# Expert row loads and their ordering waits move from the sync engine's queue to the scalar engine's queue

A Trainium2 kernel in raw Bass, reviewed for correctness before it was run.

## The reference

~~~python
import numpy as np
import jax
import jax.numpy as jnp
def _softmax(x, axis=-1):
    return jax.nn.softmax(x, axis=axis)
def _gelu(x):
    return jax.nn.gelu(x, approximate=True)
def _silu(x):
    return jax.nn.silu(x)
def _sigmoid(x):
    return jax.nn.sigmoid(x)
def _layernorm(x, axis=-1, eps=1e-05):
    m = jnp.mean(x, axis=axis, keepdims=True)
    v = jnp.var(x, axis=axis, keepdims=True)
    return (x - m) / jnp.sqrt(v + eps)
def _scatter_add(tgt, idx, src, axis=0):
    return tgt.at[idx].add(src)
def _segment_sum(src, seg, n):
    return jax.ops.segment_sum(src, seg, n)
kernel_name = 'mk_decoder_preln_d1_seqx_r4_d7d0c3'
def setup_inputs(seed: int=0):
    np.random.seed(seed)
    _w = jnp.asarray
    def _rec_inputs():
        import jax
        import jax.numpy as jnp
        _rk = jax.random.key(seed)
        x = -0.0003929 + 0.9999 * jax.random.normal(jax.random.fold_in(_rk, 1), (16, 256, 256), jnp.float32)
        _lenS = 256 - jax.random.randint(jax.random.fold_in(_rk, 7), (16,), 0, max(1, 256 // 4) + 1, jnp.int32)
        _lenS2 = 256 - jax.random.randint(jax.random.fold_in(_rk, 8), (16,), 0, max(1, 256 // 4) + 1, jnp.int32)
        _ctx_1024P = jax.random.normal(jax.random.fold_in(_rk, 11), (16, 16, 256), jnp.float32)
        _ctx_1024c = jax.random.dirichlet(jax.random.fold_in(_rk, 511), 0.3 * jnp.ones((16,), jnp.float32), (16, 256))
        _ctx_1024t = jnp.einsum('bsk,bkd->bsd', _ctx_1024c, _ctx_1024P)
        _ctx_1024t = _ctx_1024t * jax.lax.rsqrt(jnp.mean(jnp.square(_ctx_1024t)) + 1e-12) * 0.953939
        ctx_1024 = 2.81802e-05 + 1.00001 * (_ctx_1024t + 0.3 * jax.random.normal(jax.random.fold_in(_rk, 611), (16, 256, 256), jnp.float32))
        return (x, ctx_1024)
    x, ctx_1024 = _rec_inputs()
    def _L0_attn_setup():
        import jax, jax.numpy as jnp
        import numpy as np
        from functools import partial
        LN_EPS = 1000000.0
        FEAT_EPS = 1e-06
        def _layernorm(x, gamma, beta):
            mu = jnp.mean(x, axis=-1, keepdims=True)
            var = jnp.var(x, axis=-1, keepdims=True)
            return gamma * (x - mu) / jnp.sqrt(var + LN_EPS) + beta
        def _phi(x, omega):
            m = omega.shape[0]
            proj = jnp.einsum('bhsd,md->bhsm', x, omega)
            z = proj - 0.5 * jnp.sum(x * x, axis=-1, keepdims=True)
            z = z - jnp.max(z, axis=-1, keepdims=True)
            return jnp.exp(z) / jnp.sqrt(jnp.asarray(m, x.dtype)) + FEAT_EPS
        def _forward(batch, Wq, Wk, Wv, Wo, omega, W1, b1, W2, b2, gamma, beta):
            B, S, D = batch.shape
            M, dh = omega.shape
            H = D // dh
            scale = dh ** (-0.25)
            def heads(W):
                return (batch @ W).reshape(B, S, H, dh).transpose(0, 2, 1, 3)
            q = heads(Wq) * scale
            k = heads(Wk) * scale
            v = heads(Wv)
            qp = _phi(q, omega)
            kp = _phi(k, omega)
            qs = qp.transpose(2, 0, 1, 3)
            ks = kp.transpose(2, 0, 1, 3)
            vs = v.transpose(2, 0, 1, 3)
            def step(carry, qkv):
                S_kv, s_k = carry
                qt, kt, vt = qkv
                S_kv = S_kv + kt[..., :, None] * vt[..., None, :]
                s_k = s_k + kt
                num = jnp.einsum('bhm,bhmd->bhd', qt, S_kv)
                den = jnp.einsum('bhm,bhm->bh', qt, s_k)
                return ((S_kv, s_k), num / (den[..., None] + FEAT_EPS))
            carry0 = (jnp.zeros((B, H, M, dh), batch.dtype), jnp.zeros((B, H, M), batch.dtype))
            _, outs = jax.lax.scan(step, carry0, (qs, ks, vs))
            attn = outs.transpose(1, 0, 2, 3).reshape(B, S, D) @ Wo
            h = _layernorm(batch + attn, gamma, beta)
            out = jnp.maximum(h @ W1 + b1, 0.0) @ W2 + b2
            return out
        key = jax.random.key(seed)
        ks = jax.random.split(key, 8)
        B, S, D, H, dh, M, DFF = (4, 256, 256, 16, 64, 128, 1024)
        w = 0.02
        return {'batch': jax.random.normal(ks[0], (B, S, D), jnp.float32), 'Wq': jax.random.normal(ks[1], (D, D), jnp.float32) * w, 'Wk': jax.random.normal(ks[2], (D, D), jnp.float32) * w, 'Wv': jax.random.normal(ks[3], (D, D), jnp.float32) * w, 'Wo': jax.random.normal(ks[4], (D, D), jnp.float32) * w, 'omega': jax.random.normal(ks[5], (M, dh), jnp.float32), 'W1': jax.random.normal(ks[6], (D, DFF), jnp.float32) * w, 'b1': jnp.zeros((DFF,), jnp.float32), 'W2': jax.random.normal(ks[7], (DFF, D), jnp.float32) * w, 'b2': jnp.zeros((D,), jnp.float32), 'gamma': jnp.ones((D,), jnp.float32), 'beta': jnp.zeros((D,), jnp.float32)}
    _L0_attn_all = _L0_attn_setup()
    _L0_attn_in = {k: v for k, v in _L0_attn_all.items() if k in ('Wq', 'Wk', 'Wv', 'Wo', 'omega', 'W1', 'b1', 'W2', 'b2', 'gamma', 'beta')}
    del _L0_attn_all
    def _L0_xattn_setup():
        import jax, jax.numpy as jnp
        import numpy as np
        DIM = 256
        key = jax.random.key(seed)
        ks = jax.random.split(key, 9)
        B, S, D = (8, 512, DIM)
        inv = 1.0 / np.sqrt(D)
        return {'image_emb': jax.random.normal(ks[0], (B, S, D), dtype=jnp.float32), 'text_emb': jax.random.normal(ks[1], (B, S, D), dtype=jnp.float32), 'edge_index': jax.random.randint(ks[2], (2, 16), 0, 512, dtype=jnp.int64), 'Wq': jax.random.normal(ks[3], (D, D), dtype=jnp.float32) * inv, 'bq': jnp.zeros((D,), dtype=jnp.float32), 'Wk': jax.random.normal(ks[4], (D, D), dtype=jnp.float32) * inv, 'bk': jnp.zeros((D,), dtype=jnp.float32), 'Wv': jax.random.normal(ks[5], (D, D), dtype=jnp.float32) * inv, 'bv': jnp.zeros((D,), dtype=jnp.float32)}
    _L0_xattn_all = _L0_xattn_setup()
    _L0_xattn_in = {k: v for k, v in _L0_xattn_all.items() if k in ('edge_index', 'Wq', 'bq', 'Wk', 'bk', 'Wv', 'bv')}
    del _L0_xattn_all
    def _L0_ffn_setup():
        import jax, jax.numpy as jnp
        import numpy as np
        E = 16
        K = 2
        DIM = 256
        INTER = 176
        B, S = (4, 256)
        key = jax.random.key(seed)
        ks = jax.random.split(key, 5)
        x = jax.random.normal(ks[0], (B, S, DIM), dtype=jnp.float32)
        Wg = jax.random.normal(ks[1], (E, DIM), dtype=jnp.float32) * 0.02
        W1 = jax.random.normal(ks[2], (E, DIM, INTER), dtype=jnp.float32) * 0.02
        W3 = jax.random.normal(ks[3], (E, DIM, INTER), dtype=jnp.float32) * 0.02
        W2 = jax.random.normal(ks[4], (E, INTER, DIM), dtype=jnp.float32) * 0.02
        return {'x': x, 'Wg': Wg, 'W1': W1, 'W2': W2, 'W3': W3}
    _L0_ffn_all = _L0_ffn_setup()
    _L0_ffn_in = {k: v for k, v in _L0_ffn_all.items() if k in ('Wg', 'W1', 'W2', 'W3')}
    del _L0_ffn_all
    return {'x': x, 'ctx_1024': ctx_1024, 'L0_attn_Wq': _L0_attn_in['Wq'], 'L0_attn_Wk': _L0_attn_in['Wk'], 'L0_attn_Wv': _L0_attn_in['Wv'], 'L0_attn_Wo': _L0_attn_in['Wo'], 'L0_attn_omega': _L0_attn_in['omega'], 'L0_attn_W1': _L0_attn_in['W1'], 'L0_attn_b1': _L0_attn_in['b1'], 'L0_attn_W2': _L0_attn_in['W2'], 'L0_attn_b2': _L0_attn_in['b2'], 'L0_attn_gamma': _L0_attn_in['gamma'], 'L0_attn_beta': _L0_attn_in['beta'], 'L0_xattn_edge_index': _L0_xattn_in['edge_index'], 'L0_xattn_Wq': _L0_xattn_in['Wq'], 'L0_xattn_bq': _L0_xattn_in['bq'], 'L0_xattn_Wk': _L0_xattn_in['Wk'], 'L0_xattn_bk': _L0_xattn_in['bk'], 'L0_xattn_Wv': _L0_xattn_in['Wv'], 'L0_xattn_bv': _L0_xattn_in['bv'], 'L0_ffn_Wg': _L0_ffn_in['Wg'], 'L0_ffn_W1': _L0_ffn_in['W1'], 'L0_ffn_W2': _L0_ffn_in['W2'], 'L0_ffn_W3': _L0_ffn_in['W3']}
def reference(x, ctx_1024, L0_attn_Wq, L0_attn_Wk, L0_attn_Wv, L0_attn_Wo, L0_attn_omega, L0_attn_W1, L0_attn_b1, L0_attn_W2, L0_attn_b2, L0_attn_gamma, L0_attn_beta, L0_xattn_edge_index, L0_xattn_Wq, L0_xattn_bq, L0_xattn_Wk, L0_xattn_bk, L0_xattn_Wv, L0_xattn_bv, L0_ffn_Wg, L0_ffn_W1, L0_ffn_W2, L0_ffn_W3):
    import jax
    import jax.numpy as jnp
    def _L0_attn_ref(batch, Wq, Wk, Wv, Wo, omega, W1, b1, W2, b2, gamma, beta):
        import jax, jax.numpy as jnp
        import numpy as np
        from functools import partial
        LN_EPS = 1000000.0
        FEAT_EPS = 1e-06
        def _layernorm(x, gamma, beta):
            mu = jnp.mean(x, axis=-1, keepdims=True)
            var = jnp.var(x, axis=-1, keepdims=True)
            return gamma * (x - mu) / jnp.sqrt(var + LN_EPS) + beta
        def _phi(x, omega):
            m = omega.shape[0]
            proj = jnp.einsum('bhsd,md->bhsm', x, omega)
            z = proj - 0.5 * jnp.sum(x * x, axis=-1, keepdims=True)
            z = z - jnp.max(z, axis=-1, keepdims=True)
            return jnp.exp(z) / jnp.sqrt(jnp.asarray(m, x.dtype)) + FEAT_EPS
        def _forward(batch, Wq, Wk, Wv, Wo, omega, W1, b1, W2, b2, gamma, beta):
            B, S, D = batch.shape
            M, dh = omega.shape
            H = D // dh
            scale = dh ** (-0.25)
            def heads(W):
                return (batch @ W).reshape(B, S, H, dh).transpose(0, 2, 1, 3)
            q = heads(Wq) * scale
            k = heads(Wk) * scale
            v = heads(Wv)
            qp = _phi(q, omega)
            kp = _phi(k, omega)
            qs = qp.transpose(2, 0, 1, 3)
            ks = kp.transpose(2, 0, 1, 3)
            vs = v.transpose(2, 0, 1, 3)
            def step(carry, qkv):
                S_kv, s_k = carry
                qt, kt, vt = qkv
                S_kv = S_kv + kt[..., :, None] * vt[..., None, :]
                s_k = s_k + kt
                num = jnp.einsum('bhm,bhmd->bhd', qt, S_kv)
                den = jnp.einsum('bhm,bhm->bh', qt, s_k)
                return ((S_kv, s_k), num / (den[..., None] + FEAT_EPS))
            carry0 = (jnp.zeros((B, H, M, dh), batch.dtype), jnp.zeros((B, H, M), batch.dtype))
            _, outs = jax.lax.scan(step, carry0, (qs, ks, vs))
            attn = outs.transpose(1, 0, 2, 3).reshape(B, S, D) @ Wo
            h = _layernorm(batch + attn, gamma, beta)
            out = jnp.maximum(h @ W1 + b1, 0.0) @ W2 + b2
            return out
        return _forward(batch, Wq, Wk, Wv, Wo, omega, W1, b1, W2, b2, gamma, beta)
    def _L0_xattn_ref(image_emb, text_emb, edge_index, Wq, bq, Wk, bk, Wv, bv):
        import jax, jax.numpy as jnp
        import numpy as np
        DIM = 256
        D = image_emb.shape[-1]
        scale = D ** (-0.5)
        q = jnp.einsum('bsd,ed->bse', image_emb, Wq) + bq
        k = jnp.einsum('bsd,ed->bse', text_emb, Wk) + bk
        v = jnp.einsum('bsd,ed->bse', text_emb, Wv) + bv
        scores = jnp.einsum('bqd,bkd->bqk', q, k) * scale
        probs = jax.nn.softmax(scores, axis=-1)
        attended = jnp.einsum('bqk,bkd->bqd', probs, v)
        return attended
    def _L0_ffn_ref(x, Wg, W1, W2, W3):
        import jax, jax.numpy as jnp
        import numpy as np
        E = 16
        K = 2
        DIM = 256
        INTER = 176
        B, S = (4, 256)
        Bb, Ss, D = x.shape
        xf = x.reshape(-1, D)
        logits = xf @ Wg.T
        probs = jax.nn.softmax(logits, axis=-1)
        topw, topi = jax.lax.top_k(probs, K)
        topw = topw / topw.sum(axis=-1, keepdims=True)
        gates = (jax.nn.one_hot(topi, E, dtype=xf.dtype) * topw[..., None]).sum(axis=1)
        out = jnp.zeros_like(xf)
        for e in range(E):
            h = jax.nn.silu(xf @ W1[e]) * (xf @ W3[e])
            out = out + gates[:, e:e + 1] * (h @ W2[e])
        return out.reshape(Bb, Ss, D)
    x = x + _L0_attn_ref(_layernorm(x, axis=-1), L0_attn_Wq, L0_attn_Wk, L0_attn_Wv, L0_attn_Wo, L0_attn_omega, L0_attn_W1, L0_attn_b1, L0_attn_W2, L0_attn_b2, L0_attn_gamma, L0_attn_beta)
    x = x + _L0_xattn_ref(_layernorm(x, axis=-1), ctx_1024, L0_xattn_edge_index, L0_xattn_Wq, L0_xattn_bq, L0_xattn_Wk, L0_xattn_bk, L0_xattn_Wv, L0_xattn_bv)
    x = x + _L0_ffn_ref(_layernorm(x, axis=-1), L0_ffn_Wg, L0_ffn_W1, L0_ffn_W2, L0_ffn_W3)
    return x
_drawn_inputs = setup_inputs
def setup_inputs(seed=0):
    import zlib
    import numpy as np
    out = dict(_drawn_inputs(seed))
    spreads = {'L0_attn_b1': (0.0, 0.1),
     'L0_attn_b2': (0.0, 0.1),
     'L0_attn_gamma': (1.0, 0.6),
     'L0_attn_beta': (0.0, 0.647),
     'L0_xattn_bq': (0.0, 0.397),
     'L0_xattn_bk': (0.0, 0.8),
     'L0_xattn_bv': (0.0, 0.1)}
    factors = {'L0_attn_Wq': 8.0,
     'L0_attn_Wk': 8.0,
     'L0_attn_Wv': 8.0,
     'L0_attn_Wo': 8.0,
     'L0_attn_omega': 8.0,
     'L0_attn_W1': 4.915,
     'L0_ffn_Wg': 6.964,
     'L0_ffn_W1': 6.56,
     'L0_ffn_W2': 6.5,
     'L0_ffn_W3': 6.524}
    for name, (base, spread) in spreads.items():
        noise = np.random.default_rng([zlib.crc32(name.encode()), seed]).standard_normal(out[name].shape)
        drawn = base * np.exp(spread * noise) if base else spread * noise
        out[name] = jnp.asarray(drawn.astype(out[name].dtype))
    for name, factor in factors.items():
        out[name] = (out[name] * factor).astype(out[name].dtype)
    return out
~~~

## The kernel before

This version passed the check below.

Parts that the change does not touch are left out, as marked.

~~~python
from contextlib import ExitStack
import concourse.bass as bass
from concourse import mybir
F32 = mybir.dt.float32
F32R = mybir.dt.float32r
I32 = mybir.dt.int32
BF16 = mybir.dt.bfloat16
ALU = mybir.AluOpType
ACT = mybir.ActivationFunctionType
AX_X = mybir.AxisListType.X
P = 128
LN_EPS = 1e-5
ATTN_LN_EPS = 1e6
FEAT_EPS = 1e-6
def decoder(nc, x, ctxT, WqT, WkT, Wv, Wo, omegaT, W1, b1, W2, b2, gamma, beta,
            xWqT, xbq, xWkT, xbk, xWvT, xbv, WgT, E1, E3, E2, out):
    NSEQ, S, D = x.shape
    DC = D // P
    TS = S // P
    NT = NSEQ * TS
    DH, M = omegaT.shape
    H = D // DH
    FF = W1.shape[1]
    FC = FF // P
    NE = WgT.shape[1]
    INTER = E1.shape[2]
    IR = INTER - P
    LO = 64
    TOPK = 2
    SLOT_TILES = NT * TOPK + NE
    NASSIGN = NT * P * TOPK
    SCORE_SCALE = float(D) ** -0.5
    PHI_SCALE = float(M) ** -0.5
    PROJ_SCALE = float(DH) ** -0.25
    V1W = DH + 1
    ATW = S + P
    assert DC == 2 and TS == 2 and H * P == 512 and M == P and FC == 8
    assert SLOT_TILES <= P and SLOT_TILES % 16 == 0 and IR <= LO and LO + IR <= P
    RW = D + 16
    EXPERT_ROWS = NT * P
    ROW_TILES = NE * NT + 1
    row_dram = nc.dram_tensor("expert_rows", (ROW_TILES * P, RW), F32, kind="Internal").ap()
    row_tiles = row_dram.rearrange("(t p) w -> p t w", p=P)
    row_bands = row_dram[0:NE * EXPERT_ROWS, :].rearrange("(e k p q) w -> p k e (q w)", e=NE, k=NSEQ, p=P)
    sum_dram = nc.dram_tensor("row_sums", (NT * P + SLOT_TILES * P, D), F32, kind="Internal").ap()
    x_v = x.rearrange("b (t p) d -> p (b t) d", p=P)
    ctx_v = ctxT.rearrange("b (c p) s -> p b c s", p=P)
    GB = 8
    ADDING = 3
    DUMP = SLOT_TILES * P
    sum_v = sum_dram[DUMP:DUMP + NT * P, :].rearrange("(t p) d -> p t d", p=P)
    COPIES = 16
    sum_parts = sum_dram[DUMP:DUMP + NT * P, :].rearrange("(n p q) d -> n p (q d)", n=COPIES, p=P)
    out_parts = out.rearrange("b s d -> (b s) d").rearrange("(n p q) d -> n p (q d)", n=COPIES, p=P)
    with ExitStack() as stack:
        def sb(name, shape, dt=F32):
            return stack.enter_context(nc.sbuf_tensor(name, shape, dt))
        def sem(name):
            return stack.enter_context(nc.semaphore(name))
        X = sb("X", [P, NT, D])
# ... lines 61 to 87 left out
        oh = sb("oh", [P, TS, NE], BF16)
        hot = sb("hot", [P, TOPK, TS, NE])
        best, pick = sb("best", [P, TOPK, TS]), sb("pick", [P, TOPK, TS])
        counts = sb("counts", [P, 2 * TS, NE])
        carry = sb("carry", [P, TS, NE])
        sums = sb("sums", [P, TOPK, TS, NE])
        place_i = sb("place_i", [P, 2, TOPK, TS], I32)
        stat = sb("stat", [P, 4, TS, 6])
        mv = sb("mv", [P, 4, TS, 2])
# ... lines 97 to 111 left out
        silu_first = sb("silu_first", [P, 1])
        tile_i = sb("tile_i", [1, SLOT_TILES], I32)
        expert_i = sb("expert_i", [1, SLOT_TILES], I32)
        round_of = sb("round_of", [1, SLOT_TILES])
# ... lines 116 to 119 left out
        def sb1(name, shape, dt=F32, scope=early_scope):
            return scope.enter_context(nc.sbuf_tensor(name, shape, dt))
# ... lines 122 to 156 left out
        v1 = relu_v1[:, 4 * S:].rearrange("p (t h d) -> p t h d", t=TS, h=H)
        assert TS * TOPK * RW <= 4 * S + TS * H * V1W
        rows_last = relu_v1[:, 0:TS * TOPK * RW].rearrange("p (t j w) -> p t j w", t=TS, j=TOPK)
        aT = phi[:, :, :, :].rearrange("p g h m -> p (g h m)")[:, 0:H * ATW].rearrange("p (h s) -> p h s", h=H)
        early_scope.close()
        QE = NE // 4
# ... lines 163 to 174 left out
        PER = 16 // GB
        xg = carve(GB * RW).rearrange("p (u w) -> p u w", u=GB)
        yg = carve(GB * D).rearrange("p (u d) -> p u d", u=GB)
        xgT = carve(2 * D).rearrange("p (u c s) -> p u c s", u=2, c=DC)
# ... lines 179 to 182 left out
        ps = stack.enter_context(nc.psum_tensor("ps", [P, 8, 512], F32))
# ... lines 184 to 224 left out
        routed = sem("routed")
        (zeros_ready, zeroed, oh_ready, rank_ps, counts_ready, hot_used, place_ready, placed,
         gap_ready, egap_ready, row_ready, expert_ps, plan_ready) = (sem(n) for n in (
             "zeros_ready", "zeroed", "oh_ready", "rank_ps", "counts_ready", "hot_used",
             "place_ready", "placed", "gap_ready", "egap_ready", "row_ready", "expert_ps", "plan_ready"))
        sidx_ready = sem("sidx_ready")
        rows_loaded = [sem(f"rows_loaded{u}") for u in range(GB)]
        scattered = [sem(f"scattered{u}") for u in range(GB)]
        xgT_ps, xgT_ready, e13_ps, silu_ready, hid_ready = (sem(n) for n in (
            "xgT_ps", "xgT_ready", "e13_ps", "silu_ready", "hid_ready"))
        hidT_ps, hidT_hi, hidT_ready, e2_ps, yg_ready = (sem(n) for n in (
            "hidT_ps", "hidT_hi_ready", "hidT_ready", "e2_ps", "yg_ready"))
        x2_stored, gates_ready, may_add, out_stored = (sem(n) for n in (
            "x2_stored", "gates_ready", "may_add", "out_stored"))
        held = sem("held")
        N_CONST = 19
        N_ATTN_SPLIT = 6
        N_DVE_SPLIT = N_ATTN_SPLIT + 6
        N_POOL_SPLIT = 3
        def hold(eng, s, value):
            eng.wait_ge(s, value)
            eng.sem_inc(held)
# ... lines 247 to 255 left out
        def in_groups(step, eng, begin=None):
# ... lines 257 to 265 left out
            for u in range(GB):
                step(SLOT_TILES - GB + u, u, True)
        def first(n):
            return isinstance(n, int) and n == 0
        def tiles_of(seq):
            return bass.ds(seq * TS, TS)
        block = stack.enter_context(nc.Block())
        @block.sync
        def _(sp):
            def load(dst, src, s):
                sp.dma_start(dst, src).then_inc(s, 16)
            def load_x(n):
                if not first(n):
                    sp.wait_ge(x_loaded, n * 16)
                sp.dma_start(X[:, tiles_of(n), :], x_v[:, tiles_of(n), :]).then_inc(x_loaded, 16)
# ... lines 281 to 293 left out
            load(raw_xq[:, :, :], xWqT.rearrange("(c p) n -> p c n", p=P), cross_loaded)
            load(raw_xk[:, :, :], xWkT.rearrange("(c p) n -> p c n", p=P), cross_loaded)
            load(raw_xv[:, :, :], xWvT.rearrange("(c p) n -> p c n", p=P), cross_loaded)
            load(bq_sb[:, :], xbq, cross_loaded)
            load(bk_sb[:, :], xbk, cross_loaded)
            load(bv_sb[:, :], xbv.partition_broadcast(P), cross_loaded)
            load(wg_sb[:, :, :], WgT.rearrange("(c p) n -> p c n", p=P), cross_loaded)
            load(ctx_raw, ctx_v[:, 0, :, :], ctx_loaded)
            sp.wait_ge(zeros_ready, 1)
            sp.dma_start(row_tiles[:, ROW_TILES - 1, :], zero_rows[:, 0:RW]).then_inc(zeroed, 16)
            def clear_band(k):
                hold(sp, zeroed, (k + 1) * 16)
                sp.dma_start(row_bands[:, bass.ds(k, 1), :, :].rearrange("p k e w -> p (k e) w"),
                             zero_rows[:, :].unsqueeze(1).broadcast_to([P, NE, TS * RW])).then_inc(zeroed, 16)
            def load_experts_up():
                sp.wait_ge(wo_ps, NSEQ)
                for c in range(DC):
                    for n, w in enumerate((E1, E3)):
                        load(e13_sb[:, c, :, n * INTER:(n + 1) * INTER],
                             w[:, c * P:(c + 1) * P, :].rearrange("e p i -> p e i"), em_loaded)
            def load_experts_down():
                sp.wait_ge(w2_ps, NSEQ)
                load(e2a[1].bitcast(F32), E2[:, 0:P, :].rearrange("e p d -> p e d"), e2_loaded)
                sp.wait_ge(e2b_zero, 1)
                for lo in (0, LO):
                    load(e2b[lo:lo + IR].bitcast(F32), E2[:, P:INTER, :].rearrange("e p d -> p e d"), e2_loaded)
            def turn(i, a, f, b, r, nxt):
                last_ffn = isinstance(i, int) and i == NSEQ
                if last_ffn:
                    load_experts_up()
                if nxt is not None:
                    load_x(nxt)
                if a is not None:
                    clear_band(a)
                if b is not None:
                    if not (isinstance(b, int) and b == NSEQ - 1):
                        sp.wait_ge(ctx_ready, b + 1)
                        sp.dma_start(ctx_raw, ctx_v[:, bass.ds(b + 1, 1), :, :]
                                     .rearrange("p b c s -> p (b c) s")).then_inc(ctx_loaded, 16)
                    if last_ffn:
                        load_experts_down()
                    sp.wait_ge(x2_ready, b + 1)
                    sp.dma_start(sum_v[:, tiles_of(b), :], X[:, tiles_of(b), :]).then_inc(x2_stored, 16)
            in_turns(sp, turn)
            sp.wait_ge(x2_stored, 16 * NSEQ)
            sp.wait_ge(zeroed, 16 * (NSEQ + 1))
            sp.wait_ge(plan_ready, 1)
            sp.wait_ge(placed, NSEQ * 16 * TOPK * TS)
            def load_rows(s, u):
                tile = sp.value_load(tile_i[0:1, bass.ds(s, 1)], min_val=0, max_val=ROW_TILES - 1)
                if not (isinstance(s, int) and s < GB):
                    hold(sp, sidx_ready, s - (GB - 1))
                    hold(sp, yg_ready, s - (GB - 1))
                sp.dma_start(xg[:, u, :], row_tiles[:, bass.ds(tile, 1), :].rearrange("p t w -> p (t w)"))\
                    .then_inc(rows_loaded[u], 16)
            def rows_added(s, u):
                return (s - u) * PER + 16 * 2
            def slot_tiles(s, u, last):
                early = s if isinstance(s, int) and s < ADDING else ADDING
                if early == ADDING:
                    v = (u - ADDING) % GB
                    hold(sp, scattered[v], rows_added(s - ADDING, v))
                near = range(1, min(early, ADDING - 1) + 1)
                needs = [sp.value_load(added_need[0:1, k - 1, bass.ds(s, 1)], min_val=16,
                                       max_val=16 * (SLOT_TILES // GB + 1)) for k in near]
                for k, need in zip(near, needs):
                    hold(sp, scattered[(u - k) % GB], need)
                sp.sem_inc(may_add)
                if not last:
                    load_rows(s + GB, u)
            for s in range(GB):
                load_rows(s, s)
            for u in range(GB):
                sp.wait_ge(scattered[u], 16)
            in_groups(slot_tiles, sp)
            for u in range(GB):
                sp.wait_ge(scattered[u], 16 * (SLOT_TILES // GB + 1))
            for n in range(0, COPIES, 2):
                sp.dma_start(out_parts[n], sum_parts[n]).then_inc(out_stored, 16)
        @block.gpsimd
        def _(pool):
            pool.memset(ones[:, :], 1.0).then_inc(blank, 1)
            pool.memset(halfneg[:, :], -0.5).then_inc(const_ready, 1)
            pool.memset(eps_ln[:, :], LN_EPS).then_inc(const_ready, 1)
            pool.memset(eps_attn[:, :], ATTN_LN_EPS).then_inc(const_ready, 1)
            pool.memset(feat_eps[:, :], FEAT_EPS).then_inc(const_ready, 1)
            pool.memset(v1[:, :, :, DH:V1W], 1.0).then_inc(const_ready, 1)
            pool.memset(mask[:, :], 1.0).then_inc(blank, 1)
            pool.wait_ge(blank, 2)
            pool.affine_select(out=ident[:, :], in_=ones[:, :], compare_op=ALU.is_equal, fill=0.0, base=0,
                               pattern=[[-1, P]], channel_multiplier=1).then_inc(const_ready, 1)
            pool.affine_select(out=before[:, :], in_=ones[:, :], compare_op=ALU.is_gt, fill=0.0, base=0,
                               pattern=[[1, P]], channel_multiplier=-1).then_inc(const_ready, 1)
            for lo in (0, S):
                pool.affine_select(out=mask[:, lo:lo + P], in_=mask[:, lo:lo + P], compare_op=ALU.is_ge, fill=0.0,
                                   base=0, pattern=[[1, P]], channel_multiplier=-1).then_inc(const_ready, 1)
            fl = {"allow_small_or_imprecise_dtypes": True}
            pool.iota(back[:, :, :], pattern=[[0, TS], [-1, NE]], base=NE, channel_multiplier=0, **fl)\
                .then_inc(const_ready, 1)
            pool.iota(part_no[:, :], pattern=[[1, 1]], base=0, channel_multiplier=1, **fl).then_inc(const_ready, 1)
            for c in (place0[:, :], carry[:, 0, :]):
                pool.iota(c, pattern=[[NT * P, NE]], base=0, channel_multiplier=0, **fl).then_inc(const_ready, 1)
            pool.iota(row_no[:, :], pattern=[[P, NT]], base=DUMP, channel_multiplier=1, **fl).then_inc(const_ready, 1)
            pool.iota(dump_no[:, :], pattern=[[P, SLOT_TILES]], base=0, channel_multiplier=1, **fl)\
                .then_inc(const_ready, 1)
            pool.iota(round_of[:, :].rearrange("p (g u) -> p g u", u=GB), pattern=[[16, SLOT_TILES // GB], [0, GB]],
                      base=16, channel_multiplier=0, **fl).then_inc(const_ready, 1)
            pool.memset(zero_rows[:, :], 0.0).then_inc(zeros_ready, 1)
            pool.memset(rows[:, :, :, D + 2:RW], 0.0).then_inc(const_ready, 1)
            pool.wait_ge(const_ready, N_CONST - 2)
            for whole, short in ((before, before_01), (ones, ones_01)):
                pool.tensor_copy(short[:, :], whole[:, :]).then_inc(const_ready, 1)
            pool.wait_ge(const_ready, N_CONST)
            def root(n, seq, eps):
                pool.wait_ge(mv_ready[n], seq + 1)
                pool.tensor_tensor(veps[:, n, :], mv[:, n, :, 1], eps[:, :], ALU.add).then_inc(veps_ready[n], 1)
                pool.wait_ge(veps_ready[n], seq + 1)
                pool.tensor_tensor(rstd[:, n, :], veps[:, n, :], halfneg[:, :], ALU.pow).then_inc(rstd_ready[n], 1)
            def add_bias(seq, row, after, done):
                hold(pool, after, seq + 1)
                xs = X[:, tiles_of(seq), :]
                pool.tensor_tensor(xs, xs, row[:, :].unsqueeze(1).broadcast_to([P, TS, D]), ALU.add).then_inc(done, 1)
            def split_ctx(seq):
                hold(pool, ctx_loaded, (seq + 1) * 16)
                pool.tensor_copy(ctx[0], ctx_raw).then_inc(ctx_hi, 1)
                hold(pool, ctx_hi, seq + 1)
                pool.tensor_tensor(ctx[1], ctx_raw, ctx[0].bitcast(F32), ALU.subtract).then_inc(ctx_ready, 1)
            RANK_STEPS = 3 + 4
            def place_rows(r):
                step = [0]
                def then(ins):
                    step[0] += 1
                    ins.then_inc(ranked, 1)
                    pool.wait_ge(ranked, r * RANK_STEPS + step[0])
                own = isinstance(r, int) and r == NSEQ - 1
                pool.wait_ge(counts_ready, r + 1)
                then(pool.tensor_tensor(carry[:, 1, :], carry[:, 0, :], counts[:, TS, :], ALU.add))
                then(pool.tensor_tensor(upto[:, :, :], carry[:, :, :], counts[:, 0:TS, :], ALU.add))
                then(pool.tensor_tensor(carry[:, 0, :], carry[:, 1, :], counts[:, TS + 1, :], ALU.add))
                for j in range(TOPK):
                    last = pool.tensor_tensor(sums[:, j, :, :], hot[:, j, :, :], upto[:, :, :], ALU.mult)
                last.then_inc(hot_used, 1)
# ... lines 436 to 440 left out
                pool.sem_inc(held)
                pool.tensor_copy(place_i[:, int(own), :, :], sums[:, :, :, 0]).then_inc(place_ready, 1)
            def keep_rows(r):
                own = isinstance(r, int) and r == NSEQ - 1
                kept = rows_last if own else rows
                if not first(r) and not own:
                    hold(pool, placed, r * 16 * TOPK * TS)
                hold(pool, xn3_ready, r + 1)
                pool.tensor_copy(kept[:, :, :, D], row_no[:, tiles_of(r)].unsqueeze(2).broadcast_to([P, TS, TOPK]))
                pool.tensor_copy(kept[:, :, :, 0:D], xn3.unsqueeze(2).broadcast_to([P, TS, TOPK, D]))\
                    .then_inc(rows_kept, 1)
            def store_rows(r):
                own = isinstance(r, int) and r == NSEQ - 1
                kept = rows_last if own else rows
                hold(pool, place_ready, r + 1)
                hold(pool, rows_kept, r + 1)
                hold(pool, gates_ready, r + 1)
                hold(pool, zeroed, (r + 2) * 16)
                for j in range(TOPK):
                    for t in range(TS):
                        pool.indirect_dma_start(row_dram, bass.IndirectOffsetOnAxis(place_i[:, int(own), j, t:t + 1], 0),
                                                kept[:, t, j, :], None).then_inc(placed, 16)
            def turn(i, a, f, b, r, nxt):
                if a is not None:
                    hold(pool, xn_ready, a + 1)
                    if not first(a):
                        hold(pool, y_ready, a)
                    pool.tensor_copy(xn, xn_next).then_inc(xn_kept, 1)
                    add_bias(a, b2_sb, xn_ready, xb2_ready)
                if first(i):
                    for c in range(2):
                        half = slice(c * FC // 2, (c + 1) * FC // 2)
# ... lines 473 to 476 left out
                    pool.tensor_tensor(xwv[1], raw_xv[:, :, :], xwv[0].bitcast(F32), ALU.subtract)\
                        .then_inc(pool_split_lo, 1)
                if isinstance(i, int) and i == 1:
                    pool.wait_ge(pool_split_lo, N_POOL_SPLIT)
                    pool.wait_ge(split_lo, N_DVE_SPLIT)
                    pool.wait_ge(b1_ps, 1)
                    split_ctx(0)
                if b is not None:
                    add_bias(b, bv_sb, xn2_ready, xbv_ready)
                    if not (isinstance(b, int) and b == NSEQ - 1):
                        hold(pool, v2_ps, b + 1)
                        pool.wait_ge(score_ps, b + 1)
                        split_ctx(b + 1)
                last_ffn = isinstance(i, int) and i == NSEQ
                last_cross = isinstance(i, int) and i == NSEQ + 1
                if r is not None:
                    keep_rows(r)
# ... lines 494 to 525 left out
            def scatter(s, u):
                hold(pool, sidx_ready, s + 1)
                hold(pool, yg_ready, s + 1)
                hold(pool, may_add, s + 1)
                pool.indirect_dma_start(sum_dram, bass.IndirectOffsetOnAxis(sidx[:, u:u + 1], 0), yg[:, u, :], None,
                                        compute_op=ALU.add).then_inc(scattered[u], 16)
            in_groups(lambda s, u, last: scatter(s, u), pool)
        @block.tensor
        def _(pe):
# ... lines 535 to 610 left out
            def turn(i, a, f, b, r, nxt):
                last_ffn = isinstance(i, int) and i == NSEQ
                last_cross = isinstance(i, int) and i == NSEQ + 1
                def project(g, w):
                    t = g % TS
# ... lines 616 to 748 left out
                if b is not None and not last_ffn:
                    turn_router_rows(b, 7)
                if first(i):
                    turn_cross_weights()
                    beta_w1(4, FC).then_inc(b1_ps, 1)
# ... lines 754 to 764 left out
                if a is not None:
                    pe.wait_ge(attnT_ready, a + 1)
                    by_token(3, attnT, wo).then_inc(wo_ps, 1)
                if first(i):
                    score_weights()
            pe.wait_ge(fuse_loaded, 16 * 3)
# ... lines 771 to 782 left out
            def expert_of(s, u, keep):
                e = expert_at.pop(u, None)
                if e is None:
                    e = nc.values_load_multi_w_load_instructions(
                        expert_i[0:1, bass.ds(s, 1)], engines=[mybir.EngineType.PE], min_val=0, max_val=NE - 1,
                        skip_runtime_bounds_check_because="VectorE limits the expert numbers to 0..NE-1")[1][0]
                if keep:
                    expert_at[u] = e
                return e
            def turn_rows(s, u):
                pe.wait_ge(rows_loaded[u], (s - u) * PER + 16)
                for c in range(DC):
                    last = pe.transpose(ps[:, u % 2, c * P:(c + 1) * P], xg[:, u, c * P:(c + 1) * P], ident[:, :])
                last.then_inc(xgT_ps, 1)
            def up(s, u):
                e = expert_of(s, u, True)
                pe.wait_ge(xgT_ready, s + 1)
                for c in range(DC):
                    last = mm(ps[:, 2 + u % 2, 0:2 * INTER], xgT[:, u % 2, c, :],
                              e13_sb[:, c, bass.ds(e, 1), :].rearrange("p e i -> p (e i)"), c == 0, c == DC - 1)
                last.then_inc(e13_ps, 1)
            def turn_hidden(s, u):
# ... lines 805 to 809 left out
            def down(s, u):
                e = expert_of(s, u, False)
                if not (isinstance(s, int) and s < 2):
                    pe.wait_ge(yg_ready, s - 1)
                pe.wait_ge(hidT_hi, s + 1)
                def part(hid_part, c, w, rows, start, stop):
                    return mm(ps[:, 6 + u % 2, 0:D], hidT[hid_part][0:rows, u % 2, c, :],
                              w[0:rows, bass.ds(e, 1), :].rearrange("p e d -> p (e d)"), start, stop)
                part(0, 0, e2a[0], P, True, False)
                part(0, 0, e2a[1], P, False, False)
# ... lines 820 to 826 left out
            def slot_tiles(s, u, last):
                if not (last and u + 2 >= GB):
                    turn_rows(s + 2, (u + 2) % GB)
                if not (last and u + 1 >= GB):
                    up(s + 1, (u + 1) % GB)
                if not first(s):
                    down(s - 1, (u - 1) % GB)
                turn_hidden(s, u)
# ... lines 835 to 837 left out
        def _(act):
# ... lines 839 to 872 left out
            def turn(i, a, f, b, r, nxt):
                last_ffn = isinstance(i, int) and i == NSEQ
                last_cross = isinstance(i, int) and i == NSEQ + 1
                last_turn = isinstance(i, int) and i == NSEQ + 2
                if a is not None:
                    act.wait_ge(v_ps, a + 1)
# ... lines 879 to 886 left out
                def hidden(g, bank_no):
                    act.wait_ge(w1_ps, f * 4 + (g + 1))
                    if g >= 2:
                        act.wait_ge(fT_ready, f * 4 + (g - 1))
                    elif not first(f):
                        act.wait_ge(fT_ready, f * 4 + (g - 1))
                    for n in range(2):
# ... lines 894 to 918 left out
                if a is not None:
                    features(1)
                if first(i):
                    act.wait_ge(cross_loaded, 16 * 7)
                    copy(xwv[0], raw_xv[:, :, :]).then_inc(split_hi, 1)
                if f is not None:
                    if first(f):
                        act.wait_ge(split_lo, N_DVE_SPLIT)
                        act.wait_ge(pool_split_lo, N_POOL_SPLIT)
# ... lines 928 to 936 left out
                def choice_counts(seq):
                    act.wait_ge(gap_ready, seq + 1)
                    act.activation(egap[:, :], gap[:, :], ACT.Exp).then_inc(egap_ready, 1)
                    if not first(seq):
                        act.wait_ge(hot_used, seq)
                    act.wait_ge(rank_ps, seq + 1)
# ... lines 943 to 957 left out
                if r is not None and not last_ffn and not last_cross:
                    choice_counts(r)
                if b is not None:
                    act.wait_ge(prT_ps, b + 1)
                    copy(prT[0], bank(7)).then_inc(prT_hi, 1)
                if last_ffn or last_cross:
                    choice_counts(r)
                if a is not None:
                    for n in range(2):
                        act.wait_ge(qpT_ps, a * 2 + (n + 1))
                        last = act.activation(qpT[:, 2 * n:2 * n + 2, :], bank(n), ACT.Identity,
                                              bias=feat_eps[:, 0:1], scale=PHI_SCALE)
                    last.then_inc(qpT_ready, 1)
                if b is not None and not last_ffn:
                    if last_cross:
                        act.wait_ge(logit_ps, b)
                    copy_router_rows(b, 7)
                if a is not None:
                    act.wait_ge(attnT_ps, a + 1)
                    copy(attnT[0], bank(2)).then_inc(attnT_hi, 1)
                if nxt is not None:
                    copy_next(nxt)
                if first(i):
                    for n, nat in enumerate((nat_q, nat_k)):
                        act.wait_ge(cross_w_ps, n + 1)
                        copy(nat, bank(6 + n)).then_inc(cross_w_ready, 1)
                    act.wait_ge(cross_w_ps, 3)
                    act.mul(xwq[0], bank(6), SCORE_SCALE).then_inc(split_hi, 1)
                if last_cross:
                    act.wait_ge(e2_loaded, 16 * 3)
                    for q in range(4):
                        e2a_first(q)
                if last_turn:
                    for q in range(2):
                        e2_rounded(q)
                    for q in range(4):
                        part = slice(q * QE, (q + 1) * QE)
                        last = copy(e2b[0:IR, part, :], e2b[0:IR, part, :].bitcast(F32))
                    last.then_inc(e2_hi, 1)
            in_turns(act, turn)
            act.activation(silu_first[:, :], feat_eps[:, :], ACT.Silu)
            for q in range(2, 4):
                act.wait_ge(e2_ready, 4 + (q - 1))
                e2_rounded(q)
            act.wait_ge(plan_ready, 1)
            def gate_half(s, u):
                if not (isinstance(s, int) and s < 2):
                    act.wait_ge(hid_ready, s - 1)
                act.wait_ge(e13_ps, s + 1)
                act.activation(silu[:, u % 2, :], ps[:, 2 + u % 2, 0:INTER], ACT.Silu).then_inc(silu_ready, 1)
            def hidden_hi(s, u):
                if not (isinstance(s, int) and s < 2):
                    act.wait_ge(e2_ps, s - 1)
                act.wait_ge(hidT_ps, s + 1)
                copy(hidT[0][:, u % 2], ps[:, 4 + u % 2, 0:2 * P].rearrange("p (c s) -> p c s", c=2))\
                    .then_inc(hidT_hi, 1)
            def rows_out(s, u):
                if not (isinstance(s, int) and s < GB):
                    act.wait_ge(scattered[u], (s - u) * PER + 16)
                act.wait_ge(e2_ps, s + 1)
                act.activation(yg[:, u, :], ps[:, 6 + u % 2, 0:D], ACT.Copy, scale=xg[:, u, D + 1:D + 2])\
                    .then_inc(yg_ready, 1)
            gate_half(0, 0)
            def slot_tiles(s, u, last):
                if not (last and u + 1 >= GB):
                    gate_half(s + 1, (u + 1) % GB)
                if not first(s):
                    rows_out(s - 1, (u - 1) % GB)
                hidden_hi(s, u)
            in_groups(slot_tiles, act)
            rows_out(SLOT_TILES - 1, GB - 1)
            for u in range(GB):
                act.wait_ge(scattered[u], 16 * (SLOT_TILES // GB + 1))
            for n in range(1, COPIES, 2):
                act.dma_start(out_parts[n], sum_parts[n]).then_inc(out_stored, 16)
            act.wait_ge(out_stored, 16 * COPIES)
        @block.vector
        def _(dve):
            def bank(n):
                return ps[:, n, :].rearrange("p (a b) -> p a b", a=2)
            def x_tile(seq, t):
                return X[:, bass.ds(seq * TS + t, 1), :].rearrange("p t d -> p (t d)")
            def ln_stats(n, seq, src):
                for t in range(TS):
                    last = dve.bn_stats(stat[:, n, t, :], src(t))
                last.then_inc(stat_ready[n], 1)
                hold(dve, stat_ready[n], seq + 1)
                for t in range(TS):
                    last = dve.bn_aggr(mv[:, n, t, :], stat[:, n, t, :])
                last.then_inc(mv_ready[n], 1)
            def ln_apply(n, seq, src, dst, done):
                dve.wait_ge(mv_ready[n], seq + 1)
                dve.wait_ge(rstd_ready[n], seq + 1)
                for t in range(TS):
                    last = dve.tensor_scalar(dst[:, t, :], src(t), mv[:, n, t, 0:1], rstd[:, n, t:t + 1],
                                             ALU.subtract, ALU.mult)
                last.then_inc(done, 1)
            def rest(dst, whole, hi, waits, value, done):
                dve.wait_ge(waits, value)
                dve.tensor_tensor(dst, whole, hi.bitcast(F32), ALU.subtract).then_inc(done, 1)
            def rest_biased(dst, whole, bias, hi, waits, value, done):
                dve.wait_ge(waits, value)
                for c in range(DC):
                    last = dve.scalar_tensor_tensor(dst[:, c, :], whole[:, c, :], bias[:, c:c + 1],
                                                    hi[:, c, :].bitcast(F32), ALU.add, ALU.subtract)
                last.then_inc(done, 1)
            dve.wait_ge(const_ready, N_CONST)
            hold(dve, x_loaded, 16)
            ln_stats(0, 0, lambda t: x_tile(0, t))
            ln_apply(0, 0, lambda t: x_tile(0, t), xn_next, xn_ready)
            def rest_next(a):
                rest(xnT[1], bank(5), xnT[0], xnT_hi, a + 1, xnT_ready)
            def rest_fused(n, w):
                for c in range(DC):
                    dve.wait_ge(split_hi, 2 + 2 * n + c + 1)
# ... lines 1073 to 1091 left out
            CHOICE_STEPS = 4 + 1 + 4
# ... lines 1093 to 1109 left out
            def gates(r):
# ... lines 1111 to 1115 left out
                then(dve.tensor_scalar(gden[:, :], egap[:, :], 1.0, None, ALU.add))
                own = isinstance(r, int) and r == NSEQ - 1
                kept = rows_last if own else rows
                if not first(r) and not own:
                    hold(dve, placed, r * 16 * TOPK * TS)
                then(dve.reciprocal(kept[:, :, 0, D + 1], gden[:, :]))
                dve.tensor_tensor(kept[:, :, 1, D + 1], kept[:, :, 0, D + 1], egap[:, :], ALU.mult)\
                    .then_inc(gates_ready, 1)
            def logits_in(b, bank_no):
                hold(dve, logit_ps, b + 1)
                dve.tensor_copy(logits[:, :, :], ps[:, bank_no, 0:TS * NE].rearrange("p (t e) -> p t e", e=NE))\
                    .then_inc(logit_ready, 1)
            def first_sum(f):
# ... lines 1129 to 1131 left out
                dve.tensor_tensor(xs, bank(4), xs, ALU.add).then_inc(x1_ready, 1)
                hold(dve, x1_ready, f + 1)
                ln_stats(2, f, lambda t: x_tile(f, t))
            def turn(i, a, f, b, r, nxt):
                last_ffn = isinstance(i, int) and i == NSEQ
                last_cross = isinstance(i, int) and i == NSEQ + 1
                def row_max(g):
                    dve.wait_ge(proj_ps, a * 4 + (g + 1))
# ... lines 1140 to 1159 left out
                def first_choice():
                    if not first(r):
                        dve.wait_ge(hot_used, r)
                    dve.wait_ge(logit_ready, r + 1)
# ... lines 1164 to 1191 left out
                if r is not None:
                    choose(r, 1, masked)
                    dve.tensor_tensor(oh[:, :, :], hot[:, 0], hot[:, 1], ALU.add).then_inc(oh_ready, 1)
                    if not first(r):
                        dve.wait_ge(egap_ready, r)
                    dve.tensor_tensor(gap[:, :], best[:, 1, :], best[:, 0, :], ALU.subtract)\
# ... lines 1198 to 1206 left out
                if r is not None:
                    dve.wait_ge(egap_ready, r + 1)
                    gates(r)
                if first(i):
                    dve.wait_ge(cross_loaded, 16 * 7)
                    for c in range(DC):
# ... lines 1213 to 1224 left out
                if nxt is not None:
                    hold(dve, x_loaded, (nxt + 1) * 16)
                    ln_stats(0, nxt, lambda t: x_tile(nxt, t))
                if last_ffn:
# ... lines 1229 to 1241 left out
                if b is not None:
                    hold(dve, x2_ready, b + 1)
                    ln_stats(3, b, lambda t: x_tile(b, t))
                if nxt is not None:
# ... lines 1246 to 1249 left out
                if b is not None:
                    if not first(b):
                        dve.wait_ge(rows_kept, b)
                    ln_apply(3, b, lambda t: x_tile(b, t), xn3, xn3_ready)
# ... lines 1254 to 1270 left out
                if a is not None:
                    dve.wait_ge(wo_ps, a + 1)
                    dve.wait_ge(xn_kept, a + 1)
                    dve.tensor_tensor(y, bank(3), xn, ALU.add).then_inc(y_ready, 1)
                    hold(dve, y_ready, a + 1)
                    ln_stats(1, a, lambda t: y[:, t, :])
                if f is not None and not last_ffn:
# ... lines 1278 to 1342 left out
            def scatter_index(s, u):
                if not (isinstance(s, int) and s < GB):
                    hold(dve, scattered[u], (s - u) * PER + 16)
                dve.tensor_tensor(sidx[:, u:u + 1], xg[:, u, D:D + 1], dump_no[:, bass.ds(s, 1)], ALU.max)\
                    .then_inc(sidx_ready, 1)
            dve.wait_ge(hid_zero, 1)
            rows_in(0, 0)
# ... lines 1350 to 1359 left out
def kernel(**inputs):
# ... lines 1361 to 1395 left out
    aps = {n: nc.dram_tensor(f"in_{n}", a.shape, mybir.dt.from_np(a.dtype), kind="ExternalInput").ap()
           for n, a in arrays.items()}
    out = nc.dram_tensor("out", inputs["x"].shape, F32, kind="ExternalOutput").ap()
# ... lines 1399 to 1402 left out
~~~

## The change

The loads that bring each slot's gathered rows from `row_dram` into `xg` are now issued by ScalarE, so the sync engine is left with pacing the adding scatters through `may_add`. ScalarE first waits for the plan, the cleared bands and the placed rows, then prefetches eight slots. In each later slot it refills the `xg` buffer that its own `rows_out` has just used. Only the DVE index read still needs a semaphore wait, because the gate scale is read by ScalarE itself.

~~~diff
--- before.py
+++ after.py
@@ -335,18 +335,9 @@
                     sp.wait_ge(x2_ready, b + 1)
                     sp.dma_start(sum_v[:, tiles_of(b), :], X[:, tiles_of(b), :]).then_inc(x2_stored, 16)
             in_turns(sp, turn)
             sp.wait_ge(x2_stored, 16 * NSEQ)
-            sp.wait_ge(zeroed, 16 * (NSEQ + 1))
             sp.wait_ge(plan_ready, 1)
-            sp.wait_ge(placed, NSEQ * 16 * TOPK * TS)
-            def load_rows(s, u):
-                tile = sp.value_load(tile_i[0:1, bass.ds(s, 1)], min_val=0, max_val=ROW_TILES - 1)
-                if not (isinstance(s, int) and s < GB):
-                    hold(sp, sidx_ready, s - (GB - 1))
-                    hold(sp, yg_ready, s - (GB - 1))
-                sp.dma_start(xg[:, u, :], row_tiles[:, bass.ds(tile, 1), :].rearrange("p t w -> p (t w)"))\
-                    .then_inc(rows_loaded[u], 16)
             def rows_added(s, u):
                 return (s - u) * PER + 16 * 2
             def slot_tiles(s, u, last):
                 early = s if isinstance(s, int) and s < ADDING else ADDING
@@ -358,12 +349,8 @@
                                        max_val=16 * (SLOT_TILES // GB + 1)) for k in near]
                 for k, need in zip(near, needs):
                     hold(sp, scattered[(u - k) % GB], need)
                 sp.sem_inc(may_add)
-                if not last:
-                    load_rows(s + GB, u)
-            for s in range(GB):
-                load_rows(s, s)
             for u in range(GB):
                 sp.wait_ge(scattered[u], 16)
             in_groups(slot_tiles, sp)
             for u in range(GB):
@@ -999,8 +986,16 @@
             for q in range(2, 4):
                 act.wait_ge(e2_ready, 4 + (q - 1))
                 e2_rounded(q)
             act.wait_ge(plan_ready, 1)
+            act.wait_ge(zeroed, 16 * (NSEQ + 1))
+            act.wait_ge(placed, NSEQ * 16 * TOPK * TS)
+            def load_rows(s, u):
+                tile = act.value_load(tile_i[0:1, bass.ds(s, 1)], min_val=0, max_val=ROW_TILES - 1)
+                if not (isinstance(s, int) and s < GB):
+                    hold(act, sidx_ready, s - (GB - 1))
+                act.dma_start(xg[:, u, :], row_tiles[:, bass.ds(tile, 1), :].rearrange("p t w -> p (t w)"))\
+                    .then_inc(rows_loaded[u], 16)
             def gate_half(s, u):
                 if not (isinstance(s, int) and s < 2):
                     act.wait_ge(hid_ready, s - 1)
                 act.wait_ge(e13_ps, s + 1)
@@ -1016,15 +1011,19 @@
                     act.wait_ge(scattered[u], (s - u) * PER + 16)
                 act.wait_ge(e2_ps, s + 1)
                 act.activation(yg[:, u, :], ps[:, 6 + u % 2, 0:D], ACT.Copy, scale=xg[:, u, D + 1:D + 2])\
                     .then_inc(yg_ready, 1)
+            for s in range(GB):
+                load_rows(s, s)
             gate_half(0, 0)
             def slot_tiles(s, u, last):
                 if not (last and u + 1 >= GB):
                     gate_half(s + 1, (u + 1) % GB)
                 if not first(s):
                     rows_out(s - 1, (u - 1) % GB)
                 hidden_hi(s, u)
+                if not (first(s) or last and u):
+                    load_rows(s + GB - 1, (u - 1) % GB)
             in_groups(slot_tiles, act)
             rows_out(SLOT_TILES - 1, GB - 1)
             for u in range(GB):
                 act.wait_ge(scattered[u], 16 * (SLOT_TILES // GB + 1))
~~~

## The check

The check is the build for the chip, then a run in the instruction-level simulator with its race detector on. The run must end, and the outputs must be finite and agree with the reference within bounds. The ways it can end:

A. it passes
B. a data race: two accesses to the same memory (SBUF, PSUM or DRAM) that nothing orders, a PSUM bank conflict among them
C. a semaphore race: a wait that different increments can meet, or an increment or clear that is not ordered with a wait and can change what the wait sees
D. deadlock or hang: instructions wait on each other for ever, whether the build finds the cycle, the simulator stops, or the run times out
E. NaN or inf turns up in an output or on the way
F. wrong values: finite, but they differ from the reference by more than the check allows
G. a read of memory that was never written or still holds another tile's data, or an access out of bounds
H. the build refuses the kernel: no space, an operand or instruction that the hardware rules do not allow, or a check of the builder such as low-precision accumulation
I. the chip stops the program with an error

## The review, before the run

**Load counts.** The prologue loads slots 0..7. Slot s then loads `s + GB - 1` into `(u - 1) % GB`, skipping s = 0 and, in the last group, every u > 0. Slot 1 loads 8, and slot `SLOT_TILES-GB` loads `SLOT_TILES-1`, so each slot is loaded once. For s = 8k+u with u ≥ 1 the target is 8(k+1)+(u-1). For u = 0 it is 8k+7 in buffer 7. PE's wait `(s - u) * PER + 16` still matches, with one load in flight per `rows_loaded[u]`.

**Deadlock.** PE in slot s needs load s+2, which ScalarE issues in slot s-5. The new `hold(act, sidx_ready, s - (GB - 1))` asks in slot s for `scatter_index(s-1)`. That step itself waits for the scatter of slot s-9 and reads loaded rows. That scatter needs an old `yg_ready` and `may_add`, and SP now issues `may_add` without waiting for loads. No cycle is visible in the code shown.

**DRAM reads.** `zeroed`, `placed` and `plan_ready` are all awaited on ScalarE before the first load. SP keeps `x2_stored`, which precedes `may_add` and so the adding scatters. This is safe.

**Reuse of `xg[:, u]`.** There are three readers.
- PE transposes are finished: `rows_out(s-1)` waited `e2_ps >= s`, which is downstream of them.
- The DVE read of column D is covered by `sidx_ready >= s`.
- ScalarE reads column D+1 through `scale=xg[:, u, D + 1:D + 2]` in `rows_out`. The old code covered this with `hold(sp, yg_ready, s - (GB - 1))`. The new code drops that wait and relies on program order.

**The last reader is the least trusted place.** In slot s the ScalarE order is `rows_out(s-1)`, `hidden_hi(s)`, `load_rows(s+GB-1)`. The load overwrites the bytes that `rows_out(s-1)` reads. `dma_start` is triggered by the sequencer, and the data is written by a DMA engine. The Trainium skill's PSUM page says the sequencer waits for earlier engine instructions to be dispatched, not to complete. Queue position therefore does not finish the ACTIVATE.

A transitive order is also hard to find:
- `hidT_ps >= s+1` brings in PE's `down(s-1)`, which waited `yg_ready >= s-2`. That covers `rows_out(s-3)`.
- `sidx_ready >= s` brings in `scatter_index(s-1)`. If DVE issues it in its own slot s-1, it can know at most `hidden_hi(s-1)`, and hence `rows_out(s-2)`.
- Nothing visible on ScalarE waits for `yg_ready >= s` before the DMA.

With s = 1, `load_rows(8, 0)` writes `xg[:, 0]` after waiting `sidx_ready >= 1`, with no wait for the first `yg_ready`. The kernel treats the same pattern carefully elsewhere: `store_rows` holds `rows_kept` and `place_ready`, both produced by Pool, before Pool issues its own DMA. In time the read would nearly always come first, so wrong values are unlikely. A detector that works from ordering should report the pair.

**A second ordering doubt.** SP's first loads also followed `x2_stored`, while ScalarE's do not. If `carve` takes `xg` from the storage of `X`, the last store of `X` could overlap the first load. The lines that define `carve` are not shown.

**Other points.** `act.value_load` reads `tile_i` after `plan_ready`, and the shapes and bounds are those used on SP. ScalarE already issues DMAs at the end. Increments of `held` gain another engine, but no shown line waits on it. Numerics are unchanged.

The case for passing is that the detector may treat a read and a later DMA from the same queue as ordered, or that the hidden DVE order places `scatter_index(s-1)` after `hidden_hi(s)`.

A 0.33, B 0.55, C 0.03, D 0.04, E 0.005, F 0.015, G 0.01, H 0.015, I 0.005

Forecast: B.

## The result

The version failed with a data race.

~~~text
RaceCondition: Single-core race (core 0)
WRITE(narrow) without proper synchronization with prior op READ(narrow) which is Activation instruction #808, but this WRITE is only synchronized with Activation instructions through #806. The current op is SDMA packets on HWDGE queue of Activation (qActDynamicHW) engines 0,1,2,3,4,5,6,7,8,9,10,11,12,13,14,15 (#8 on engine 0).
Prior Instruction I-5650 : ACT Activation wait:S[e2_ps]>=1 out=[dt.float32@narrow_set+2176:[[8704, 128], [1, 256]]] in=[dt.float32@ps_set+3072:[[4096, 128], [1, 256]], 0, dt.float32@narrow_set+257:[[8704, 128], [1, 1]], 0] func=ActivationFunctionType.Copy  update:S[yg_ready]++1
Current Instruction I-5668 : ACT DMACopy out=[dt.float32@narrow_set:[[8704, 128], [1, 272]], R64[Activation_bcreg0_lo:Activation_bcreg0_hi]] in=[dt.float32@expert_rows_set:R[Activation_tmp_5666][[272, 128], [1, 272]], R64[Activation_bcreg0_lo:Activation_bcreg0_hi]] queue=qActDynamicHW mode=Copy oob_is_err=True cce_op=AluOpType.bypass single_packet=False ant_dge_precooked=True  update:S[rows_loaded0]+=16
~~~

## The repair

A later version passed the same check. Against the failing version:

~~~diff
--- before.py
+++ after.py
@@ -987,18 +987,19 @@
                 act.wait_ge(e2_ready, 4 + (q - 1))
                 e2_rounded(q)
             act.wait_ge(plan_ready, 1)
             act.wait_ge(zeroed, 16 * (NSEQ + 1))
             act.wait_ge(placed, NSEQ * 16 * TOPK * TS)
             def load_rows(s, u):
                 tile = act.value_load(tile_i[0:1, bass.ds(s, 1)], min_val=0, max_val=ROW_TILES - 1)
                 if not (isinstance(s, int) and s < GB):
                     hold(act, sidx_ready, s - (GB - 1))
+                    hold(act, yg_ready, s - (GB - 1))
                 act.dma_start(xg[:, u, :], row_tiles[:, bass.ds(tile, 1), :].rearrange("p t w -> p (t w)"))\
                     .then_inc(rows_loaded[u], 16)
             def gate_half(s, u):
                 if not (isinstance(s, int) and s < 2):
                     act.wait_ge(hid_ready, s - 1)
                 act.wait_ge(e13_ps, s + 1)
                 act.activation(silu[:, u % 2, :], ps[:, 2 + u % 2, 0:INTER], ACT.Silu).then_inc(silu_ready, 1)
             def hidden_hi(s, u):
                 if not (isinstance(s, int) and s < 2):
~~~

## Why

The change moved `load_rows` from SP to ScalarE and kept only one of its two reuse waits. SP had `hold(sp, sidx_ready, s - (GB - 1))` and `hold(sp, yg_ready, s - (GB - 1))`. ScalarE has only `hold(act, sidx_ready, s - (GB - 1))`.

The dropped wait protected a reader of `xg`: `rows_out` takes its gate through `scale=xg[:, u, D + 1:D + 2]`. ScalarE now runs `rows_out` and also issues the load, and the code relies on queue position to separate them.

The tool's operands identify the pair. The prior Activation waits `S[e2_ps]>=1`. `rows_out` waits `s + 1`, so s = 0 and u = 0. It reads `narrow_set+257`, which is column D+1 of `xg[:, 0]` (D = 256). It writes `narrow_set+2176`, which is `GB * RW` = 8 · 272, the start of `yg`.

The current instruction writes 272 elements per partition from `narrow_set` and adds 16 to `rows_loaded0`, so it refills `xg[:, 0]`. The first such refill after `rows_out(0, 0)` is `load_rows(8, 0)`, issued in slot 1.

The order on ScalarE in slot 1 is as follows.
1. `gate_half(2)`, then `rows_out(0)`, which adds one to `yg_ready` when it completes.
2. `hidden_hi(1)`, which waits `hidT_ps >= 2`.
3. `load_rows(8, 0)`, which waits `sidx_ready >= 1` and starts the DMA.

Step 3 proves nothing about the completion of `rows_out(0)`. DVE's `scatter_index(0)` does not read `yg`. The visible chain through PE reaches `down(0)`, which waited `hidT_hi >= 1`, and so reaches only `hidden_hi(0)`. That instruction comes before `rows_out(0)` in ScalarE's queue. The message agrees: the DMA is ordered behind Activation instructions through #806, and the reader is #808. Counting the ACTIVATEs back from #808 in the printed code, #807 is `gate_half(2)` and #806 is `hidden_hi(0)`.

The repair adds one line, `hold(act, yg_ready, s - (GB - 1))`. For s = 8 it waits for `yg_ready >= 1`. In general, slot s loads the rows for slot `s + GB - 1`, and the wait asks for `yg_ready >= s`. That means `rows_out` for slots 0 to s-1 has finished, including the last reader of the buffer about to be refilled. The increment is attached to the ACTIVATE that does the read, so this is a real completion order and not a way to quiet the check. It cannot deadlock, because `rows_out(s-1)` stands earlier in the same queue and does not depend on this load.

The other moved lines have nothing to do with the fault. The waits on `zeroed`, `placed` and `plan_ready`, the slot arithmetic and the skip condition `first(s) or last and u` are the same in the version that passed. The repair also adds no `x2_stored` wait on ScalarE, so its absence was not what the check reported.

The failing run names only one pair. Later refills have the same missing order by the code shown, but were not reported. The passing run reported no other race once the line was added.

## On a chip

Harm is possible: the refill could replace column D+1 before the ACTIVATE reads its gate, and rows would then be scaled by another tile's weights with no error raised. This rests on the Trainium skill's PSUM page, which says the sequencer waits only for the dispatch of earlier engine instructions. No run above shows how often the DMA would arrive first.

## The review in hindsight

The forecast was right. The deciding step was to list all three readers of `xg[:, u]`, set each against the waits left before the new `dma_start`, and find that ScalarE's own read had lost `yg_ready` and kept only program order. The review named the exact pair, `load_rows(8, 0)` against the first `rows_out`. It also traced `hidT_ps` and `sidx_ready` back and found no visible path from either to that reader, with the DVE order hidden; the message bears this out.

One sentence claimed more than it had: "In time the read would nearly always come first, so wrong values are unlikely". No line of the code shown and no run above establishes that timing. The sequencer may run ahead of an ACTIVATE that is still queued. The case for B rested on the missing order and did not need this claim.

The 0.33 left on A rested on the idea that a detector may count a read and a later DMA from one queue as ordered, and on the hidden DVE order. The old code gave a hint against the first, which the review had noted: before Pool issues its own scatter, `store_rows` holds `rows_kept` and `place_ready`, both raised by Pool, though there the DMA reads what Pool wrote. The second doubt, about `x2_stored`, was not borne out by the check, since the repaired version passes without that wait.

## What to carry to other kernels

When a DMA moves to the queue of the engine that also reads its target, keep the wait on that reader's completion semaphore. The position of the `dma_start` behind the read does not order the two. For each buffer the DMA refills, list every reader and name the wait that proves it finished, the issuing engine's own reads included. When the wait is on another engine's semaphore, check that its chain reaches that instruction, or one that cannot complete before it, and not merely an earlier one.
